# Spectra of v: even and odd combinations precomputed on GpSimd in place of accumulating matmul pairs, a smaller DFT table, and odd_part stored inside halves

A Trainium2 kernel in raw Bass, reviewed for correctness before it was run.

## The reference

~~~python
import numpy as np
import jax
import jax.numpy as jnp
def _softmax(x, axis=-1):
    return jax.nn.softmax(x, axis=axis)
def _gelu(x):
    return jax.nn.gelu(x, approximate=True)
def _silu(x):
    return jax.nn.silu(x)
def _sigmoid(x):
    return jax.nn.sigmoid(x)
def _layernorm(x, axis=-1, eps=1e-05):
    m = jnp.mean(x, axis=axis, keepdims=True)
    v = jnp.var(x, axis=axis, keepdims=True)
    return (x - m) / jnp.sqrt(v + eps)
def _scatter_add(tgt, idx, src, axis=0):
    return tgt.at[idx].add(src)
def _segment_sum(src, seg, n):
    return jax.ops.segment_sum(src, seg, n)
kernel_name = 'mk_flamingo_gated_d1_seqx_r2_bb7289'
def setup_inputs(seed: int=0):
    np.random.seed(seed)
    _w = jnp.asarray
    def _rec_inputs():
        import jax
        import jax.numpy as jnp
        _rk = jax.random.key(seed)
        x = -0.000125 + 0.9999 * jax.random.normal(jax.random.fold_in(_rk, 1), (8, 512, 2048), jnp.float32)
        _lenS = 512 - jax.random.randint(jax.random.fold_in(_rk, 7), (8,), 0, max(1, 512 // 4) + 1, jnp.int32)
        _lenS2 = 512 - jax.random.randint(jax.random.fold_in(_rk, 8), (8,), 0, max(1, 512 // 4) + 1, jnp.int32)
        _ctx_4096P = jax.random.normal(jax.random.fold_in(_rk, 11), (8, 16, 2048), jnp.float32)
        _ctx_4096c = jax.random.dirichlet(jax.random.fold_in(_rk, 511), 0.3 * jnp.ones((16,), jnp.float32), (8, 512))
        _ctx_4096t = jnp.einsum('bsk,bkd->bsd', _ctx_4096c, _ctx_4096P)
        _ctx_4096t = _ctx_4096t * jax.lax.rsqrt(jnp.mean(jnp.square(_ctx_4096t)) + 1e-12) * 0.953939
        ctx_4096 = -1.52775e-05 + 0.999936 * (_ctx_4096t + 0.3 * jax.random.normal(jax.random.fold_in(_rk, 611), (8, 512, 2048), jnp.float32))
        _g = jax.random.normal(jax.random.fold_in(_rk, 9001), (2, 1), jnp.float32)
        _g = jnp.sign(_g) * jnp.maximum(jnp.abs(_g), 1.0) + (_g == 0) * 1.0
        g_xattn = _g[0]
        g_ffn = _g[1]
        return (x, ctx_4096, g_xattn, g_ffn)
    x, ctx_4096, g_xattn, g_ffn = _rec_inputs()
    def _L0_xattn_setup():
        import jax, jax.numpy as jnp
        import numpy as np
        H = 8
        C = 2
        def _autocorrelation(Q, K, V):
            B, L, D = Q.shape
            d = D // H
            q = Q.reshape(B, L, H, d).transpose(0, 2, 1, 3)
            k = K.reshape(B, L, H, d).transpose(0, 2, 1, 3)
            v = V.reshape(B, L, H, d).transpose(0, 2, 1, 3)
            qf = jnp.fft.fft(q, axis=2)
            kf = jnp.fft.fft(k, axis=2)
            corr = jnp.fft.ifft(qf * jnp.conj(kf), axis=2).real
            topk = int(C * np.log(L))
            w, idx = jax.lax.top_k(corr.transpose(0, 1, 3, 2), topk)
            w = jax.nn.softmax(w, axis=-1)
            pos = jnp.arange(L)[:, None]
            out = jnp.zeros_like(v)
            for i in range(topk):
                g = jnp.minimum(idx[:, :, None, :, i] + pos, L - 1)
                out = out + w[:, :, None, :, i] * jnp.take_along_axis(v, g, axis=2)
            return out.transpose(0, 2, 1, 3).reshape(B, L, D)
        key = jax.random.key(seed)
        k1, k2, k3 = jax.random.split(key, 3)
        B, L, D = (16, 256, 2048)
        Q = jax.random.normal(k1, (B, L, D), dtype=jnp.float32)
        K = jax.random.normal(k2, (B, L, D), dtype=jnp.float32)
        V = jax.random.normal(k3, (B, L, D), dtype=jnp.float32)
        return {'Q': Q, 'K': K, 'V': V}
    _L0_xattn_all = _L0_xattn_setup()
    _L0_xattn_in = {k: v for k, v in _L0_xattn_all.items() if k in ()}
    del _L0_xattn_all
    def _L0_ffn_setup():
        import jax, jax.numpy as jnp
        import numpy as np
        B, S, D, O, E, R = (4, 1024, 2048, 2048, 8, 16)
        SCALING = 32.0 / 16.0
        MAX_THRESHOLD = 0.125
        key = jax.random.key(seed)
        ks = jax.random.split(key, 8)
        return {'x': jax.random.normal(ks[0], (B, S, D), jnp.float32), 'W_base': jax.random.normal(ks[1], (O, D), jnp.float32) * (1.0 / np.sqrt(D)), 'b_base': jax.random.normal(ks[2], (O,), jnp.float32) * 0.02, 'W_gate': jax.random.normal(ks[3], (E, D), jnp.float32) * (1.0 / np.sqrt(D)), 'W_thr': jax.random.normal(ks[4], (D,), jnp.float32) * (1.0 / np.sqrt(D)), 'b_thr': jax.random.normal(ks[5], (1,), jnp.float32) * 0.02, 'A_w': jax.random.normal(ks[6], (E, R, D), jnp.float32) * (1.0 / np.sqrt(D)), 'B_w': jax.random.normal(ks[7], (E, O, R), jnp.float32) * (1.0 / np.sqrt(R))}
    _L0_ffn_all = _L0_ffn_setup()
    _L0_ffn_in = {k: v for k, v in _L0_ffn_all.items() if k in ('W_base', 'b_base', 'W_gate', 'W_thr', 'b_thr', 'A_w', 'B_w')}
    del _L0_ffn_all
    return {'x': x, 'ctx_4096': ctx_4096, 'g_xattn': g_xattn, 'g_ffn': g_ffn, 'L0_ffn_W_base': _L0_ffn_in['W_base'], 'L0_ffn_b_base': _L0_ffn_in['b_base'], 'L0_ffn_W_gate': _L0_ffn_in['W_gate'], 'L0_ffn_W_thr': _L0_ffn_in['W_thr'], 'L0_ffn_b_thr': _L0_ffn_in['b_thr'], 'L0_ffn_A_w': _L0_ffn_in['A_w'], 'L0_ffn_B_w': _L0_ffn_in['B_w']}
def reference(x, ctx_4096, g_xattn, g_ffn, L0_ffn_W_base, L0_ffn_b_base, L0_ffn_W_gate, L0_ffn_W_thr, L0_ffn_b_thr, L0_ffn_A_w, L0_ffn_B_w):
    import jax
    import jax.numpy as jnp
    def _L0_xattn_ref(Q, K, V):
        import jax, jax.numpy as jnp
        import numpy as np
        H = 8
        C = 2
        def _autocorrelation(Q, K, V):
            B, L, D = Q.shape
            d = D // H
            q = Q.reshape(B, L, H, d).transpose(0, 2, 1, 3)
            k = K.reshape(B, L, H, d).transpose(0, 2, 1, 3)
            v = V.reshape(B, L, H, d).transpose(0, 2, 1, 3)
            qf = jnp.fft.fft(q, axis=2)
            kf = jnp.fft.fft(k, axis=2)
            corr = jnp.fft.ifft(qf * jnp.conj(kf), axis=2).real
            topk = int(C * np.log(L))
            w, idx = jax.lax.top_k(corr.transpose(0, 1, 3, 2), topk)
            w = jax.nn.softmax(w, axis=-1)
            pos = jnp.arange(L)[:, None]
            out = jnp.zeros_like(v)
            for i in range(topk):
                g = jnp.minimum(idx[:, :, None, :, i] + pos, L - 1)
                out = out + w[:, :, None, :, i] * jnp.take_along_axis(v, g, axis=2)
            return out.transpose(0, 2, 1, 3).reshape(B, L, D)
        return _autocorrelation(Q, K, V)
    def _L0_ffn_ref(x, W_base, b_base, W_gate, W_thr, b_thr, A_w, B_w):
        import jax, jax.numpy as jnp
        import numpy as np
        B, S, D, O, E, R = (4, 1024, 2048, 2048, 8, 16)
        SCALING = 32.0 / 16.0
        MAX_THRESHOLD = 0.125
        base = jnp.einsum('bsd,od->bso', x, W_base) + b_base
        xf = x.reshape(-1, D)
        gate = jax.nn.softmax(xf @ W_gate.T, axis=-1)
        thr = jax.nn.sigmoid(xf @ W_thr + b_thr[0]) * MAX_THRESHOLD
        adapted = gate - thr[:, None]
        selected = (adapted >= 0).astype(x.dtype)
        w = adapted * selected
        wsum = jnp.sum(w, axis=-1, keepdims=True)
        wsum = jnp.where(wsum == 0, jnp.ones_like(wsum), wsum)
        w = w / wsum
        h = jnp.einsum('nd,erd->ner', xf, A_w)
        moe = jnp.einsum('ner,ne,eor->no', h, w, B_w) * SCALING
        return base + moe.reshape(base.shape)
    x = x + jnp.tanh(g_xattn[0]) * _L0_xattn_ref(_layernorm(x, axis=-1), ctx_4096, ctx_4096)
    x = x + jnp.tanh(g_ffn[0]) * _L0_ffn_ref(_layernorm(x, axis=-1), L0_ffn_W_base, L0_ffn_b_base, L0_ffn_W_gate, L0_ffn_W_thr, L0_ffn_b_thr, L0_ffn_A_w, L0_ffn_B_w)
    return x
_drawn_inputs = setup_inputs
def setup_inputs(seed=0):
    import zlib
    import numpy as np
    out = dict(_drawn_inputs(seed))
    spreads = {}
    factors = {'L0_ffn_b_base': 5.933}
    for name, (base, spread) in spreads.items():
        noise = np.random.default_rng([zlib.crc32(name.encode()), seed]).standard_normal(out[name].shape)
        drawn = base * np.exp(spread * noise) if base else spread * noise
        out[name] = jnp.asarray(drawn.astype(out[name].dtype))
    for name, factor in factors.items():
        out[name] = (out[name] * factor).astype(out[name].dtype)
    return out
~~~

## The kernel before

This version passed the check below.

Parts that the change does not touch are left out, as marked.

~~~python
import concourse.bass as bass
from concourse import mybir
from contextlib import ExitStack
import numpy as np
B, L, D = 8, 512, 2048
C = 512
HALF = L // 2
NCH = D // C
STEPS = B * NCH
CT = C // 128
TT = L // 128
TOPK = int(2 * np.log(L))
EPS = 1e-5
ROWS = B * L // 128
E, R = 8, 16
KD = D // 128
NG = E * R + E + 1
SCALING = 2.0
MAX_THRESHOLD = 0.125
N_SCALE, W_SCALE = 16.0, 64.0
ER, OR, EI, OI = range(4)
Q_COLS, W_COLS, V_COLS, P_COLS, O_COLS = 4 * 2 * 128, 4 * 2 * 128, 6 * 128, 4 * HALF, 4 * 128
Q_AT, W_AT = 0, Q_COLS
V_AT = W_AT + W_COLS
P_AT = V_AT + V_COLS
O_AT = P_AT + P_COLS
I_AT = O_AT + O_COLS
def dft_tables():
    g = np.arange(128)[None, :].astype(np.float64)
    even, odd, half = 2 * np.pi * 2 * g / L, 2 * np.pi * (2 * g + 1) / L, np.pi
    def forward(at):
        at = at[:, None]
        ei = -np.sin(even * at)
        return np.cos(even * at), np.cos(odd * at), ei, -np.sin(odd * at)
    t = np.arange(HALF).astype(np.float64)
    q = np.stack(forward(t - 127.5))
    q[EI, :, 0] = -np.sin(half * (t - 127.5))
    w = np.stack(forward(t))
    w[EI, :, 0] = np.cos(half * t)
    m = 112 - 16 * (np.arange(128) // 16) + np.arange(128) % 16 + 0.5
    v = np.stack(forward(m))
    v[EI, :, 0] = -np.sin(half * m)
    v = np.concatenate([v, -v[OR:OR + 1], -v[OI:OI + 1]])
    def by_block(a, rows):
        return a.reshape(a.shape[0], rows, 128, 128).transpose(2, 0, 1, 3).reshape(128, -1)
    p = np.stack([np.cos(even.T * t), np.cos(odd.T * t), -np.sin(even.T * t), -np.sin(odd.T * t)], axis=1) * 2 / L
    p[0, ER] /= 2
    p[0, EI] = np.cos(half * t) / L
    o = np.stack([np.cos(even.T * m), np.cos(odd.T * m), np.sin(even.T * m), np.sin(odd.T * m)], axis=1) * 2 / L
    o[0, ER] /= 2
    o[0, EI] = -np.sin(half * m) / L
    parts = [by_block(q, 2), by_block(w, 2), by_block(v, 1), p.reshape(128, -1), o.reshape(128, -1), np.eye(128)]
    return (np.concatenate(parts, axis=1).astype(np.float32),)
def newton(dve, step, done, sqrt_done, sqrt_n, var, std, tmp, mean, scale, bias, factor):
    ALU = mybir.AluOpType
# ... lines 56 to 61 left out
    dve.wait_ge(step, done + 3)
    dve.tensor_scalar(tmp[:, :], tmp[:, :], -0.5 * factor, 1.5 * factor, ALU.mult, ALU.add).then_inc(step, 1)
    dve.wait_ge(step, done + 4)
    dve.tensor_tensor(scale[:, :], scale[:, :], tmp[:, :], ALU.mult).then_inc(step, 1)
# ... lines 66 to 68 left out
def flamingo_kernel(nc, x, ctx_v, g_xattn, g_ffn, w_base, b_base, w_gate, w_thr, b_thr, a_w, b_w,
                    tables, out):
    f32, f16 = mybir.dt.float32, mybir.dt.float16
    ALU, ACT, AX = mybir.AluOpType, mybir.ActivationFunctionType, mybir.AxisListType
    ds = bass.ds
    x2 = nc.dram_tensor("x2_scratch", (B, L, D), f32, kind="Internal").ap()
# ... lines 75 to 84 left out
    with whole:
        def sem(name):
            return whole.enter_context(nc.semaphore(name))
        def keep(name, shape, dt=f32):
            return whole.enter_context(nc.sbuf_tensor(name, shape, dt))
# ... lines 90 to 92 left out
        gate_neg = keep("gate_neg", [128, 1])
        norm = keep("norm", [128, D])
        banks = whole.enter_context(nc.psum_tensor("bank", [128, 8, 512], f32))
        bank = [banks[:, n, :] for n in range(8)]
        b_loaded = sem("b_loaded")
        ident_loaded, gates_loaded, gates_ready = sem("ident_loaded"), sem("gates_loaded"), sem("gates_ready")
        with ExitStack() as s:
            def sb(name, shape, dt=f32):
                return s.enter_context(nc.sbuf_tensor(name, shape, dt))
            table = sb("table", [128, I_AT])
            q_tab = table[:, Q_AT:W_AT].rearrange("p (a j g) -> p a j g", a=4, j=2)
            w_tab = table[:, W_AT:V_AT].rearrange("p (a j g) -> p a j g", a=4, j=2)
            v_tab = table[:, V_AT:P_AT].rearrange("p (a g) -> p a g", a=6)
            p_tab = table[:, P_AT:O_AT].rearrange("p (a q) -> p a q", a=4)
            o_tab = table[:, O_AT:I_AT].rearrange("p (a q) -> p a q", a=4)
            xt = sb("xt", [128, TT, C])
            qf = sb("qf", [128, TT, C])
            vt = sb("vt", [128, 4, C])
            v_sym = sb("v_sym", [128, 4, C])
            v_last = sb("v_last", [128, 1, C])
            spec_v1 = sb("spec_v1", [128, 2, 5, C])
            spec_v = sb("spec_v", [128, 2, 5, C])
            prod_a = sb("prod_a", [128, 4, C])
            prod_b = sb("prod_b", [128, 4, C])
            odd_part = sb("odd_part", [128, CT, HALF])
            halves = sb("halves", [128, CT, C])
            corr = sb("corr", [128, CT, C])
            top = sb("top", [128, CT, 16])
            neg_max, w_sum, w_inv = sb("neg_max", [128, CT]), sb("w_sum", [128, CT]), sb("w_inv", [128, CT])
            wt = sb("wt", [128, TT, C])
            spec_o = sb("spec_o", [128, 2, 4, C])
            term = sb("term", [128, 4, 2, C])
            ei_scale = sb("ei_scale", [128, 1])
            xres = sb("xres", [128, 2, 2, 2, C])
            xstat = sb("xstat", [128, TT, C])
            x_stats = sb("x_stats", [128, TT, NCH, 6])
            mv, var, std, tmp = sb("mv", [128, TT, 2]), sb("var", [128, TT]), sb("std", [128, TT]), sb("tmp", [128, TT])
            ln1_scale, ln1_bias = sb("ln1_scale", [128, TT]), sb("ln1_bias", [128, TT])
            v_dc = sb("v_dc", [1, 2, 1, C])
            early = [prod_a[:, :, :], halves[:, :, :], corr[:, :, :], wt[:, :, :]]
            table_loaded = sem("table_loaded")
            ei_scale_set = sem("ei_scale_set")
            x_loaded, v_loaded, v_last_loaded = sem("x_loaded"), sem("v_loaded"), sem("v_last_loaded")
            res_loaded, x2_stored = [sem("res_loaded0"), sem("res_loaded1")], [sem("x2_stored0"), sem("x2_stored1")]
            dc_loaded = [sem("dc_loaded0"), sem("dc_loaded1")]
            early_loaded = [sem(f"early_loaded{n}") for n in range(NCH)]
            xstat_loaded, xstat_used = sem("xstat_loaded"), sem("xstat_used")
            ln1_var, ln1_sqrt, ln1_ready = sem("ln1_var"), sem("ln1_sqrt"), sem("ln1_ready")
            mv_made, ln1_step = sem("mv_made"), sem("ln1_step")
            x_normed, q_folded, v_symmed, v_shifted = sem("x_normed"), sem("q_folded"), sem("v_symmed"), sem("v_shifted")
            q_made, q_used, v_made, v_copied = sem("q_made"), sem("q_used"), sem("v_made"), sem("v_copied")
            prod_made, corr_made, odd_copied, corr_split = (sem("prod_made"), sem("corr_made"), sem("odd_copied"),
                                                            sem("corr_split"))
            max_step, top_ready, exp_made, w_made, w_scaled = (sem("max_step"), sem("top_ready"), sem("exp_made"),
                                                               sem("w_made"), sem("w_scaled"))
            w_turned, w_copied, wspec_made = sem("w_turned"), sem("w_copied"), sem("wspec_made")
            term_made, term_added, dc_added, out_made = (sem("term_made"), sem("term_added"), sem("dc_added"),
                                                         sem("out_made"))
            cos_added, sine_added = sem("cos_added"), sem("sine_added")
            block = s.enter_context(nc.Block())
            LOOP, TURN = (2, STEPS - 6), NCH
            def least(i):
                return i if isinstance(i, int) else LOOP[0]
            def most(i):
                return i if isinstance(i, int) else LOOP[1] - 1
            def steps(eng, step):
                for i in range(LOOP[0]):
                    step(i, i % 2, i % NCH)
                with eng.Fori(0, (LOOP[1] - LOOP[0]) // TURN) as m:
                    for u in range(LOOP[0], LOOP[0] + TURN):
                        step(TURN * m + u, u % 2, u % NCH)
                for i in range(LOOP[1], STEPS + 1):
                    step(i, i % 2, i % NCH)
            def X(par):
                return banks[:, 4 * par:4 * par + 4, :]
            def pair(four, n):
                return four[:, 2 * n:2 * n + 2, :]
            @block.sync
            def _(sp):
                def load_v(i):
                    if least(i) >= 1:
                        sp.wait_ge(v_symmed, 2 * i)
                    b, c = i // NCH, (i % NCH) * C
                    sp.nop(nofuse=True)
# ... lines 177 to 180 left out
                def load_v_last(i):
                    if least(i) >= 1:
                        sp.wait_ge(v_shifted, i)
                    b, c = i // NCH, (i % NCH) * C
                    sp.nop(nofuse=True)
# ... lines 186 to 225 left out
                load_v_last(0)
                sp.dma_start(table[:, :], tables[:, 0:I_AT]).then_inc(table_loaded, 16)
                for n in range(NCH):
                    sp.dma_start(early[n], x_t[0, :, :, n * C:(n + 1) * C]).then_inc(early_loaded[n], 16)
# ... lines 230 to 243 left out
                def step(i, par, phase):
# ... lines 245 to 248 left out
                    if i + 1 < STEPS:
                        load_dc(i + 1, 1 - par)
                    if i + NCH + 2 < STEPS:
                        load_stats(i + NCH + 2)
                    if i + 2 < STEPS:
                        load_x(i + 2)
                    if i + 3 < STEPS:
                        load_v(i + 3)
                    if i >= 1:
                        store(i - 1, 1 - par)
                for i in range(STEPS + 1):
                    step(i, i % 2, i % NCH)
                for par in range(2):
                    sp.wait_ge(x2_stored[par], 160 * (STEPS // 2))
            @block.tensor
            def _(pe):
                def v_spectra(n, four):
                    real, imag = pair(four, 0), pair(four, 1)
                    if least(n) >= 2:
                        pe.wait_ge(term_made, 12 * (n - 2) + 10)
                    pe.wait_ge(v_shifted, n + 1)
                    pe.matmul(real[:, 0, :], v_tab[:, ER, :], v_sym[:, 1, :], start=True, stop=True)
                    pe.matmul(real[:, 1, :], v_tab[:, OR, :], v_sym[:, 1, :], start=True, stop=True).then_inc(v_made, 1)
                    if least(n) >= 2:
                        pe.wait_ge(term_made, 12 * (n - 2) + 12)
                    pe.wait_ge(v_symmed, 2 * (n + 1))
                    pe.matmul(imag[:, 0, :], v_tab[:, EI, :], v_sym[:, 3, :], start=True, stop=True)
                    pe.matmul(imag[:, 1, :], v_tab[:, OI, :], v_sym[:, 3, :], start=True, stop=True).then_inc(v_made, 1)
                    pe.wait_ge(v_copied, 4 * n + 1)
                    pe.matmul(real[:, 0, :], v_tab[:, ER, :], v_sym[:, 0, :], start=True, stop=False)
                    pe.matmul(real[:, 0, :], v_tab[:, ER, :], v_sym[:, 1, :], start=False, stop=True)
                    pe.matmul(real[:, 1, :], v_tab[:, OR, :], v_sym[:, 0, :], start=True, stop=False)
                    pe.matmul(real[:, 1, :], v_tab[:, 4, :], v_sym[:, 1, :], start=False, stop=True).then_inc(v_made, 1)
                    pe.wait_ge(v_copied, 4 * n + 2)
                    pe.matmul(imag[:, 0, :], v_tab[:, EI, :], v_sym[:, 2, :], start=True, stop=False)
                    pe.matmul(imag[:, 0, :], v_tab[:, EI, :], v_sym[:, 3, :], start=False, stop=True)
                    pe.matmul(imag[:, 1, :], v_tab[:, OI, :], v_sym[:, 2, :], start=True, stop=False)
                    pe.matmul(imag[:, 1, :], v_tab[:, 5, :], v_sym[:, 3, :], start=False, stop=True).then_inc(v_made, 1)
                def q_spectra(i, four):
                    pe.wait_ge(q_folded, 2 * (i + 1))
                    for half in range(2):
                        pe.wait_ge(v_copied, 4 * i + 3 + half)
                        for row in range(2):
                            for j in range(2):
                                mm = pe.matmul(pair(four, half)[:, row, :], q_tab[:, 2 * half + row, j, :],
                                               qf[:, 2 * row + j, :], start=(j == 0), stop=(j == 1))
                        mm.then_inc(q_made, 1)
                def turn_w(c, four):
                    for y in range(2):
                        if least(c) >= 1:
                            pe.wait_ge(sine_added, 4 * (c - 1) + 2 * (y + 1))
                        for ct in range(CT):
                            if y == 0:
                                pe.wait_ge(w_scaled, 4 * c + ct + 1)
                            for k in range(2):
                                j = 2 * y + k
                                mm = pe.transpose(pair(four, y)[:, k, ct * 128:(ct + 1) * 128],
                                                  corr[:, ct, j * 128:(j + 1) * 128], ident[:, :])
                        mm.then_inc(w_turned, 1)
                def w_spectra(c, mine, other):
                    for y in range(2):
                        for half in range(2):
# ... lines 311 to 322 left out
                            mm.then_inc(wspec_made, 1)
                def correlate(i, four):
                    pe.wait_ge(prod_made, 2 * (i + 1))
                    for ct in range(CT):
# ... lines 327 to 334 left out
                    mm.then_inc(corr_made, 1)
                def out_tiles(c, four, h):
                    if most(c) + 1 < STEPS:
                        pe.wait_ge(corr_split, 2 * (c + 2))
                    pe.wait_ge(term_added, 8 * c + (4 if h == 1 else 8))
                    to = pair(four, 1 - h)
# ... lines 341 to 365 left out
            def _(act):
                def normalise(i):
                    act.wait_ge(x_loaded, 16 * (i + 1))
                    act.wait_ge(ln1_ready, i // NCH + 1)
                    for t in range(TT):
                        act.activation(xt[:, t, :], xt[:, t, :], ACT.Identity, bias=ln1_bias[:, t:t + 1],
                                       scale=ln1_scale[:, t:t + 1]).then_inc(x_normed, 1)
                def copy_v(n, par, four, whole_v):
                    real, imag = pair(four, 0), pair(four, 1)
                    spec = (spec_v if whole_v else spec_v1)[:, par]
                    first = 4 * n + 2 * whole_v
                    if not whole_v and least(n) >= 2:
                        act.wait_ge(term_made, 12 * (n - 1))
                    act.wait_ge(v_made, first + 1)
                    act.activation(spec[:, 0:2, :], real[:, 0:1, :].to_broadcast([128, 2, C]), ACT.Copy)
                    act.activation(spec[:, 2, :], real[:, 1, :], ACT.Copy).then_inc(v_copied, 1)
                    act.wait_ge(v_made, first + 2)
                    act.activation(spec[:, 3, :], imag[:, 0, :], ACT.Copy, scale=ei_scale[:, :])
                    act.activation(spec[:, 4, :], imag[:, 1, :], ACT.Copy)
                    act.wait_ge(v_copied, first + 1)
                    act.activation(spec[0:1, 0, :], imag[0:1, 0, :], ACT.Copy).then_inc(v_copied, 1)
                def copy_w(c, four):
                    if least(c) >= 1:
                        act.wait_ge(wspec_made, 4 * c)
                    for y in range(2):
                        act.wait_ge(w_turned, 2 * c + y + 1)
                        act.activation(wt[:, 2 * y:2 * y + 2, :], pair(four, y), ACT.Copy).then_inc(w_copied, 1)
                def copy_odd(i, four):
                    if least(i) >= 1:
                        act.wait_ge(corr_split, 2 * i)
                    act.wait_ge(corr_made, i + 1)
                    act.activation(odd_part[:, :, :], four[:, :, HALF:C], ACT.Copy).then_inc(odd_copied, 1)
                def exponentials(i):
                    act.wait_ge(top_ready, 1 + 4 * i)
                    for ct in range(CT):
                        act.activation(halves[:, ct, :], corr[:, ct, :], ACT.Exp, bias=neg_max[:, ct:ct + 1])\
                           .then_inc(exp_made, 1)
                def scale_w(i):
                    act.wait_ge(top_ready, 4 * (i + 1))
                    for ct in range(CT):
                        act.activation(corr[:, ct, :], corr[:, ct, :], ACT.Copy, scale=w_inv[:, ct:ct + 1])\
                           .then_inc(w_scaled, 1)
                def deviation(b):
                    act.wait_ge(ln1_var, b + 1)
                    act.activation(std[:, :], var[:, :], ACT.Sqrt).then_inc(ln1_sqrt, 1)
                act.wait_ge(ei_scale_set, 2)
                copy_v(0, 0, X(0), False)
                copy_v(0, 0, X(0), True)
                deviation(0)
                normalise(0)
                act.wait_ge(gates_loaded, 32)
                act.activation(gates[:, :], gates_raw[:, :], ACT.Tanh).then_inc(gates_ready, 1)
                act.wait_ge(gates_ready, 1)
                act.activation(gate_neg[:, :], gates[:, 0:1], ACT.Copy, scale=-1.0).then_inc(gates_ready, 1)
                act.wait_ge(gates_ready, 2)
                def step(i, par, phase):
# ... lines 422 to 440 left out
            def _(dve):
                def shift_v(n):
                    dve.wait_ge(v_last_loaded, 16 * (n + 1))
                    dve.wait_ge(v_symmed, 2 * n + 1)
                    dve.scalar_tensor_tensor(out=v_sym[:, 0:2, :], in0=v_last[:, :, :].to_broadcast([128, 2, C]), scalar=-2.0,
                                             in1=v_sym[:, 0:2, :], op0=ALU.mult, op1=ALU.add).then_inc(v_shifted, 1)
                def q_times_k(i, par, four):
                    k = spec_v[:, par]
                    real, imag = pair(four, 0), pair(four, 1)
# ... lines 450 to 453 left out
                    dve.tensor_tensor(prod_a[:, 0:2, :], real, k[:, 1:3, :], ALU.mult)
                    dve.tensor_tensor(prod_b[:, 2:4, :], real, k[:, 3:5, :], ALU.mult).then_inc(q_used, 1)
                    dve.wait_ge(q_made, 2 * i + 2)
                    dve.tensor_tensor(prod_b[:, 0:2, :], imag, k[:, 3:5, :], ALU.mult)
                    dve.tensor_tensor(prod_a[:, 2:4, :], imag, k[:, 0:3:2, :], ALU.mult).then_inc(q_used, 1)
                def w_times_v(c, par, mine, other, y):
                    v, v1 = spec_v[:, par], spec_v1[:, par]
                    o0r, o0i, o1r, o1i = spec_o[:, 0, 0:2, :], spec_o[:, 0, 2:4, :], spec_o[:, 1, 0:2, :], spec_o[:, 1, 2:4, :]
                    if y == 0:
# ... lines 463 to 466 left out
                        dve.wait_ge(wspec_made, 4 * c + 1)
                        dve.tensor_tensor(o0r, real, v[:, 1:3, :], ALU.mult).then_inc(term_made, 1)
                        dve.tensor_tensor(term[:, 0], real, v[:, 3:5, :], ALU.mult).then_inc(term_made, 1)
                        dve.tensor_tensor(o1r, real, v1[:, 1:3, :], ALU.mult).then_inc(term_made, 1)
                        dve.tensor_tensor(term[:, 1], real, v1[:, 3:5, :], ALU.mult).then_inc(term_made, 1)
                        dve.wait_ge(dc_loaded[par], 16 * (c // 2 + 1))
                        dve.wait_ge(term_made, 12 * c + 3)
                        dve.scalar_tensor_tensor(out=spec_o[0:1, :, 0, :], in0=v_dc[:, par, :, :].to_broadcast([1, 2, C]), scalar=float(L),
                                                 in1=spec_o[0:1, :, 0, :], op0=ALU.mult, op1=ALU.add).then_inc(dc_added, 1)
                        dve.wait_ge(wspec_made, 4 * c + 2)
                        dve.tensor_tensor(term[:, 2], imag, v[:, 3:5, :], ALU.mult).then_inc(term_made, 1)
                        dve.tensor_tensor(o0i, imag, v[:, 0:3:2, :], ALU.mult).then_inc(term_made, 1)
                        dve.tensor_tensor(term[:, 3], imag, v1[:, 3:5, :], ALU.mult).then_inc(term_made, 1)
                        dve.tensor_tensor(o1i, imag, v1[:, 0:3:2, :], ALU.mult).then_inc(term_made, 1)
                    else:
                        real, imag = pair(other, 0), pair(other, 1)
                        dve.wait_ge(wspec_made, 4 * c + 3)
                        dve.wait_ge(term_added, 8 * c + 1)
                        dve.tensor_tensor(term[:, 2], real, v1[:, 1:3, :], ALU.mult).then_inc(term_made, 1)
                        dve.wait_ge(term_added, 8 * c + 2)
                        dve.tensor_tensor(term[:, 0], real, v1[:, 3:5, :], ALU.mult).then_inc(term_made, 1)
                        dve.wait_ge(wspec_made, 4 * c + 4)
                        dve.wait_ge(term_added, 8 * c + 3)
                        dve.tensor_tensor(term[:, 3], imag, v1[:, 3:5, :], ALU.mult).then_inc(term_made, 1)
                        dve.wait_ge(term_added, 8 * c + 4)
                        dve.tensor_tensor(term[:, 1], imag, v1[:, 0:3:2, :], ALU.mult).then_inc(term_made, 1)
                def largest(i, four):
                    if least(i) >= 1:
                        dve.wait_ge(w_turned, 2 * i)
                    dve.wait_ge(odd_copied, i + 1)
                    e = four[:, :, 0:HALF]
                    dve.tensor_tensor(corr[:, :, 0:HALF], e, odd_part[:, :, :], ALU.add).then_inc(corr_split, 1)
                    dve.tensor_tensor(corr[:, :, HALF:C], e, odd_part[:, :, :], ALU.subtract).then_inc(corr_split, 1)
                    base = 12 * i
                    dve.wait_ge(corr_split, 2 * (i + 1))
                    for ct in range(CT):
                        if ct == 0:
                            dve.nop(nofuse=True)
                        dve.max(top[:, ct, 0:8], corr[:, ct, :]).then_inc(max_step, 1)
                    dve.wait_ge(max_step, base + 4)
                    dve.tensor_scalar(neg_max[:, :], top[:, :, 0], -1.0, None, ALU.mult).then_inc(top_ready, 1)
                    for ct in range(CT):
                        dve.match_replace(prod_a[:, ct, :], top[:, ct, 0:8], corr[:, ct, :], -3.0e38)\
                           .then_inc(max_step, 1)
                    for ct in range(CT):
                        dve.wait_ge(max_step, base + 4 + ct + 1)
                        dve.nop(nofuse=True)
                        dve.max(top[:, ct, 8:16], prod_a[:, ct, :]).then_inc(max_step, 1)
                def select(i):
                    for ct in range(CT):
                        dve.wait_ge(max_step, 12 * i + 8 + ct + 1)
                        dve.wait_ge(exp_made, 4 * i + ct + 1)
                        dve.scalar_tensor_tensor(out=corr[:, ct, :], in0=corr[:, ct, :], scalar=top[:, ct, TOPK - 1:TOPK],
                                                 in1=halves[:, ct, :], op0=ALU.is_ge, op1=ALU.mult,
                                                 accum_out=w_sum[:, ct:ct + 1]).then_inc(w_made, 1)
                    dve.wait_ge(w_made, 4 * (i + 1))
                    dve.reciprocal(w_inv[:, :], w_sum[:, :]).then_inc(top_ready, 3)
                def residual(c, par, four):
                    dve.wait_ge(res_loaded[par], 160 * (c // 2 + 1))
                    for h in (1, 0):
# ... lines 527 to 530 left out
                    for n, h in enumerate((1, 0)):
                        dve.wait_ge(cos_added, 2 * c + n + 1)
                        for at, gate in enumerate((gates[:, 0:1], gate_neg[:, :])):
                            dve.scalar_tensor_tensor(out=xres[:, par, h, at, :], in0=pair(four, 1 - h)[:, 1, :], scalar=gate,
                                                     in1=xres[:, par, h, at, :], op0=ALU.mult, op1=ALU.add).then_inc(sine_added, 1)
                def take_stats(n, chunk, early_from=None):
                    if early_from is not None:
# ... lines 538 to 544 left out
                def variance(b):
# ... lines 546 to 550 left out
                    dve.wait_ge(mv_made, b + 1)
                    dve.tensor_scalar(var[:, :], mv[:, :, 1], EPS, None, ALU.add).then_inc(ln1_var, 1)
                def scales(b):
                    newton(dve, ln1_step, 6 * b, ln1_sqrt, b + 1, var, std, tmp, mv[:, :, 0], ln1_scale, ln1_bias, 1.0)
# ... lines 555 to 583 left out
                scales(0)
                dve.wait_ge(gates_ready, 2)
                take_stats(NCH, 0)
                steps(dve, step)
            @block.gpsimd
            def _(pool):
                def fold_v(n):
                    pool.wait_ge(v_loaded, 160 * (n + 1))
                    if least(n) >= 1:
                        pool.wait_ge(v_made, 4 * n)
                    pool.tensor_tensor(v_sym[:, 0:2, :], vt[:, 0:2, :], vt[:, 2:4, :], ALU.add).then_inc(v_symmed, 1)
                    pool.tensor_tensor(v_sym[:, 2:4, :], vt[:, 0:2, :], vt[:, 2:4, :], ALU.subtract).then_inc(v_symmed, 1)
                def fold_q(i):
                    if least(i) >= 1:
                        pool.wait_ge(q_made, 2 * i)
                    pool.wait_ge(x_normed, 4 * (i + 1))
                    pool.tensor_tensor(qf[:, 0:2, :], xt[:, 0:2, :], xt[:, 2:4, :], ALU.add).then_inc(q_folded, 1)
                    pool.tensor_tensor(qf[:, 2:4, :], xt[:, 0:2, :], xt[:, 2:4, :], ALU.subtract).then_inc(q_folded, 1)
                def sum_qk(i):
                    pool.wait_ge(q_used, 2 * (i + 1))
                    pool.tensor_tensor(prod_a[:, 0:2, :], prod_a[:, 0:2, :], prod_b[:, 0:2, :], ALU.add)\
                        .then_inc(prod_made, 1)
                    pool.tensor_tensor(prod_a[:, 2:4, :], prod_a[:, 2:4, :], prod_b[:, 2:4, :], ALU.subtract)\
                        .then_inc(prod_made, 1)
                def sum_wv(c):
                    o0r, o0i, o1r, o1i = spec_o[:, 0, 0:2, :], spec_o[:, 0, 2:4, :], spec_o[:, 1, 0:2, :], spec_o[:, 1, 2:4, :]
                    todo = [(o0r, ALU.add, 2, 5, 0), (o0i, ALU.subtract, 0, 6, 0), (o1r, ALU.add, 3, 7, 0),
                            (o1i, ALU.subtract, 1, 8, 0), (o0r, ALU.add, 2, 9, 1), (o0i, ALU.subtract, 0, 10, 2),
                            (o0r, ALU.add, 3, 11, 5), (o0i, ALU.add, 1, 12, 6)]
                    pool.wait_ge(dc_added, c + 1)
                    for to, sign, buffer, made, own in todo:
                        pool.wait_ge(term_made, 12 * c + made)
                        if own:
                            pool.wait_ge(term_added, 8 * c + own)
                        pool.tensor_tensor(to, to, term[:, buffer], sign).then_inc(term_added, 1)
                pool.memset(ei_scale[:, :], 1.0).then_inc(ei_scale_set, 1)
                pool.wait_ge(ei_scale_set, 1)
                pool.memset(ei_scale[0:1, :], 0.0).then_inc(ei_scale_set, 1)
                fold_v(0)
                fold_q(0)
                fold_v(1)
                def step(i, par, phase):
                    if most(i) < STEPS:
                        sum_qk(i)
                    if least(i) >= 1:
                        sum_wv(i - 1)
                    if most(i) + 1 < STEPS:
                        fold_q(i + 1)
                    if most(i) + 2 < STEPS:
                        fold_v(i + 2)
                steps(pool, step)
        with ExitStack() as s:
            def sb(name, shape, dt=f32):
                return s.enter_context(nc.sbuf_tensor(name, shape, dt))
            w_hi, w_lo = sb("w_hi", [128, KD, D], f16), sb("w_lo", [128, KD, D], f16)
            ag_hi, ag_lo = sb("ag_hi", [128, KD, NG], f16), sb("ag_lo", [128, KD, NG], f16)
            b_hi, b_lo = sb("b_hi", [128, D], f16), sb("b_lo", [128, D], f16)
# ... lines 641 to 658 left out
            NW = D // 128
            JOBS = NW + 3
            EARLY = 4
            DESCALE = 1.0 / (N_SCALE * W_SCALE)
# ... lines 663 to 688 left out
            FLOOP = (2, ROWS - 2)
# ... lines 690 to 701 left out
            with nc.Block() as block:
# ... lines 703 to 818 left out
                def _(act):
# ... lines 820 to 832 left out
                    def turned_hi(i):
                        if fleast(i) >= 1:
                            act.wait_ge(base_made, i)
                        for q in range(4):
                            act.wait_ge(turned, 4 * i + q + 1)
                            act.activation(nt_hi[:, 4 * q:4 * q + 4, :].rearrange("p k t -> p (k t)"),
                                           turn_bank[q % 2][:, :], ACT.Copy).then_inc(nt_hi_made, 1)
                    def gating(i):
                        act.wait_ge(logits_made, i + 1)
# ... lines 842 to 851 left out
                    def hw_hi(i):
                        if fleast(i) >= 1:
                            act.wait_ge(dense_made, 4 * i)
                        act.wait_ge(hw_turned, i + 1)
                        act.activation(hwt_hi[:, :], hw_bank[:, 0:128], ACT.Copy).then_inc(hwt_hi_made, 1)
                    def step(i, par):
                        gating(i)
# ... lines 859 to 869 left out
                def _(dve):
                    def weights_lo(first, last):
                        for g in range(first, last):
                            dve.wait_ge(wt_hi, g + 1)
                            dve.scalar_tensor_tensor(out=weight_target(g // 4, g % 4, 1), in0=weight_bank(g // 4, g % 4),
                                                     scalar=W_SCALE, in1=weight_target(g // 4, g % 4, 0), op0=ALU.mult,
                                                     op1=ALU.subtract).then_inc(wt_lo, 1)
                    def statistics(i, x2):
                        for q in range(NCH):
# ... lines 879 to 883 left out
                        dve.wait_ge(ln2_step, LN2_OPS * i + 2)
                        dve.tensor_scalar(var[:, :], mv[:, 1:2], EPS, None, ALU.add).then_inc(ln2_step, 1)
                        if fleast(i) >= 1:
                            dve.wait_ge(normed, i)
                        newton(dve, ln2_step, LN2_OPS * i + 3, ln2_sqrt, i + 1, var, std, tmp, mv[:, 0:1],
                               ln2_scale, ln2_bias, N_SCALE)
                    def turned_lo(i, first, last):
                        if first == 0 and fleast(i) >= 1:
                            dve.wait_ge(base_made, i)
                        for q in range(first, last):
                            dve.wait_ge(nt_hi_made, 4 * i + q + 1)
                            dve.tensor_tensor(nt_lo[:, 4 * q:4 * q + 4, :].rearrange("p k t -> p (k t)"),
                                              turn_bank[q % 2][:, :],
                                              nt_hi[:, 4 * q:4 * q + 4, :].rearrange("p k t -> p (k t)"),
                                              ALU.subtract).then_inc(nt_lo_made, 1)
                    def gating(i):
                        done = [0]
# ... lines 901 to 923 left out
                    def hw_lo(i):
                        if fleast(i) >= 1:
                            dve.wait_ge(dense_made, 4 * i)
                        dve.wait_ge(hwt_hi_made, i + 1)
                        dve.tensor_tensor(hwt_lo[:, :], hw_bank[:, 0:128], hwt_hi[:, :], ALU.subtract).then_inc(hwt_lo_made, 1)
                    def finish(i, par):
                        dve.wait_ge(bias_added, i + 1)
                        for o in range(4):
                            cols = slice(o * 512, (o + 1) * 512)
                            dve.wait_ge(dense_made, 4 * i + o + 1)
                            dve.scalar_tensor_tensor(out=row[:, par, cols], in0=dense[o][:, :], scalar=out_gate[:, :],
                                                     in1=row[:, par, cols], op0=ALU.mult, op1=ALU.add).then_inc(out_ready, 1)
                    def step(i, par):
                        gating(i)
# ... lines 938 to 957 left out
                @block.gpsimd
                def _(pool):
                    def step(i, par):
                        if fmost(i) == 0:
                            pool.wait_ge(x2_loaded[0], 16)
                        pool.wait_ge(normed, i + 1)
                        pool.tensor_tensor(row[:, par, :], row[:, par, :], bias[:, :], ALU.add).then_inc(bias_added, 1)
                    pool.wait_ge(bias_ready, 3)
                    tiles(pool, step)
_INS = ['x', 'ctx_4096', 'g_xattn', 'g_ffn', 'L0_ffn_W_base', 'L0_ffn_b_base', 'L0_ffn_W_gate', 'L0_ffn_W_thr',
        'L0_ffn_b_thr', 'L0_ffn_A_w', 'L0_ffn_B_w']
def kernel(**inputs):
# ... lines 970 to 973 left out
    for name, a in [(n, inputs[n]) for n in _INS] + list(zip(("tables",), dft_tables())):
        a = np.ascontiguousarray(a)
        arrays[f"in_{name}_dram"] = a
        args.append(nc.dram_tensor(f"in_{name}_dram", a.shape, mybir.dt.from_np(a.dtype), kind="ExternalInput").ap())
    out = nc.dram_tensor("out_0_dram", (B, L, D), mybir.dt.float32, kind="ExternalOutput").ap()
# ... lines 979 to 982 left out
~~~

## The change

The second pass of `v_spectra` spent eight matmuls on sums and differences of folded halves of v, and needed two negated table blocks for the differences. The change has GpSimd form these combinations once per step in a new `join_v`: differences go to `v_odd`, sums go in place into `v_sym` rows 0 and 2. Each output then needs one matmul, and the table shrinks from six v blocks to four. `odd_part` moves into the first half of `halves`, which pays for `v_odd`.

~~~diff
--- before.py
+++ after.py
@@ -18,9 +18,9 @@
 SCALING = 2.0
 MAX_THRESHOLD = 0.125
 N_SCALE, W_SCALE = 16.0, 64.0
 ER, OR, EI, OI = range(4)
-Q_COLS, W_COLS, V_COLS, P_COLS, O_COLS = 4 * 2 * 128, 4 * 2 * 128, 6 * 128, 4 * HALF, 4 * 128
+Q_COLS, W_COLS, V_COLS, P_COLS, O_COLS = 4 * 2 * 128, 4 * 2 * 128, 4 * 128, 4 * HALF, 4 * 128
 Q_AT, W_AT = 0, Q_COLS
 V_AT = W_AT + W_COLS
 P_AT = V_AT + V_COLS
 O_AT = P_AT + P_COLS
@@ -39,9 +39,8 @@
     w[EI, :, 0] = np.cos(half * t)
     m = 112 - 16 * (np.arange(128) // 16) + np.arange(128) % 16 + 0.5
     v = np.stack(forward(m))
     v[EI, :, 0] = -np.sin(half * m)
-    v = np.concatenate([v, -v[OR:OR + 1], -v[OI:OI + 1]])
     def by_block(a, rows):
         return a.reshape(a.shape[0], rows, 128, 128).transpose(2, 0, 1, 3).reshape(128, -1)
     p = np.stack([np.cos(even.T * t), np.cos(odd.T * t), -np.sin(even.T * t), -np.sin(odd.T * t)], axis=1) * 2 / L
     p[0, ER] /= 2
@@ -101,22 +100,23 @@
                 return s.enter_context(nc.sbuf_tensor(name, shape, dt))
             table = sb("table", [128, I_AT])
             q_tab = table[:, Q_AT:W_AT].rearrange("p (a j g) -> p a j g", a=4, j=2)
             w_tab = table[:, W_AT:V_AT].rearrange("p (a j g) -> p a j g", a=4, j=2)
-            v_tab = table[:, V_AT:P_AT].rearrange("p (a g) -> p a g", a=6)
+            v_tab = table[:, V_AT:P_AT].rearrange("p (a g) -> p a g", a=4)
             p_tab = table[:, P_AT:O_AT].rearrange("p (a q) -> p a q", a=4)
             o_tab = table[:, O_AT:I_AT].rearrange("p (a q) -> p a q", a=4)
             xt = sb("xt", [128, TT, C])
             qf = sb("qf", [128, TT, C])
             vt = sb("vt", [128, 4, C])
             v_sym = sb("v_sym", [128, 4, C])
+            v_odd = sb("v_odd", [128, 2, C])
             v_last = sb("v_last", [128, 1, C])
             spec_v1 = sb("spec_v1", [128, 2, 5, C])
             spec_v = sb("spec_v", [128, 2, 5, C])
             prod_a = sb("prod_a", [128, 4, C])
             prod_b = sb("prod_b", [128, 4, C])
-            odd_part = sb("odd_part", [128, CT, HALF])
             halves = sb("halves", [128, CT, C])
+            odd_part = halves[:, :, 0:HALF]
             corr = sb("corr", [128, CT, C])
             top = sb("top", [128, CT, 16])
             neg_max, w_sum, w_inv = sb("neg_max", [128, CT]), sb("w_sum", [128, CT]), sb("w_inv", [128, CT])
             wt = sb("wt", [128, TT, C])
@@ -139,8 +139,9 @@
             xstat_loaded, xstat_used = sem("xstat_loaded"), sem("xstat_used")
             ln1_var, ln1_sqrt, ln1_ready = sem("ln1_var"), sem("ln1_sqrt"), sem("ln1_ready")
             mv_made, ln1_step = sem("mv_made"), sem("ln1_step")
             x_normed, q_folded, v_symmed, v_shifted = sem("x_normed"), sem("q_folded"), sem("v_symmed"), sem("v_shifted")
+            v_joined = sem("v_joined")
             q_made, q_used, v_made, v_copied = sem("q_made"), sem("q_used"), sem("v_made"), sem("v_copied")
             prod_made, corr_made, odd_copied, corr_split = (sem("prod_made"), sem("corr_made"), sem("odd_copied"),
                                                             sem("corr_split"))
             max_step, top_ready, exp_made, w_made, w_scaled = (sem("max_step"), sem("top_ready"), sem("exp_made"),
@@ -270,21 +271,17 @@
                     pe.matmul(real[:, 0, :], v_tab[:, ER, :], v_sym[:, 1, :], start=True, stop=True)
                     pe.matmul(real[:, 1, :], v_tab[:, OR, :], v_sym[:, 1, :], start=True, stop=True).then_inc(v_made, 1)
                     if least(n) >= 2:
                         pe.wait_ge(term_made, 12 * (n - 2) + 12)
-                    pe.wait_ge(v_symmed, 2 * (n + 1))
                     pe.matmul(imag[:, 0, :], v_tab[:, EI, :], v_sym[:, 3, :], start=True, stop=True)
                     pe.matmul(imag[:, 1, :], v_tab[:, OI, :], v_sym[:, 3, :], start=True, stop=True).then_inc(v_made, 1)
                     pe.wait_ge(v_copied, 4 * n + 1)
-                    pe.matmul(real[:, 0, :], v_tab[:, ER, :], v_sym[:, 0, :], start=True, stop=False)
-                    pe.matmul(real[:, 0, :], v_tab[:, ER, :], v_sym[:, 1, :], start=False, stop=True)
-                    pe.matmul(real[:, 1, :], v_tab[:, OR, :], v_sym[:, 0, :], start=True, stop=False)
-                    pe.matmul(real[:, 1, :], v_tab[:, 4, :], v_sym[:, 1, :], start=False, stop=True).then_inc(v_made, 1)
+                    pe.wait_ge(v_joined, 2 * (n + 1))
+                    pe.matmul(real[:, 0, :], v_tab[:, ER, :], v_sym[:, 0, :], start=True, stop=True)
+                    pe.matmul(real[:, 1, :], v_tab[:, OR, :], v_odd[:, 0, :], start=True, stop=True).then_inc(v_made, 1)
                     pe.wait_ge(v_copied, 4 * n + 2)
-                    pe.matmul(imag[:, 0, :], v_tab[:, EI, :], v_sym[:, 2, :], start=True, stop=False)
-                    pe.matmul(imag[:, 0, :], v_tab[:, EI, :], v_sym[:, 3, :], start=False, stop=True)
-                    pe.matmul(imag[:, 1, :], v_tab[:, OI, :], v_sym[:, 2, :], start=True, stop=False)
-                    pe.matmul(imag[:, 1, :], v_tab[:, 5, :], v_sym[:, 3, :], start=False, stop=True).then_inc(v_made, 1)
+                    pe.matmul(imag[:, 0, :], v_tab[:, EI, :], v_sym[:, 2, :], start=True, stop=True)
+                    pe.matmul(imag[:, 1, :], v_tab[:, OI, :], v_odd[:, 1, :], start=True, stop=True).then_inc(v_made, 1)
                 def q_spectra(i, four):
                     pe.wait_ge(q_folded, 2 * (i + 1))
                     for half in range(2):
                         pe.wait_ge(v_copied, 4 * i + 3 + half)
@@ -393,9 +390,9 @@
                 def copy_odd(i, four):
                     if least(i) >= 1:
                         act.wait_ge(corr_split, 2 * i)
                     act.wait_ge(corr_made, i + 1)
-                    act.activation(odd_part[:, :, :], four[:, :, HALF:C], ACT.Copy).then_inc(odd_copied, 1)
+                    act.activation(odd_part, four[:, :, HALF:C], ACT.Copy).then_inc(odd_copied, 1)
                 def exponentials(i):
                     act.wait_ge(top_ready, 1 + 4 * i)
                     for ct in range(CT):
                         act.activation(halves[:, ct, :], corr[:, ct, :], ACT.Exp, bias=neg_max[:, ct:ct + 1])\
@@ -494,10 +491,10 @@
                     if least(i) >= 1:
                         dve.wait_ge(w_turned, 2 * i)
                     dve.wait_ge(odd_copied, i + 1)
                     e = four[:, :, 0:HALF]
-                    dve.tensor_tensor(corr[:, :, 0:HALF], e, odd_part[:, :, :], ALU.add).then_inc(corr_split, 1)
-                    dve.tensor_tensor(corr[:, :, HALF:C], e, odd_part[:, :, :], ALU.subtract).then_inc(corr_split, 1)
+                    dve.tensor_tensor(corr[:, :, 0:HALF], e, odd_part, ALU.add).then_inc(corr_split, 1)
+                    dve.tensor_tensor(corr[:, :, HALF:C], e, odd_part, ALU.subtract).then_inc(corr_split, 1)
                     base = 12 * i
                     dve.wait_ge(corr_split, 2 * (i + 1))
                     for ct in range(CT):
                         if ct == 0:
@@ -592,8 +589,14 @@
                     if least(n) >= 1:
                         pool.wait_ge(v_made, 4 * n)
                     pool.tensor_tensor(v_sym[:, 0:2, :], vt[:, 0:2, :], vt[:, 2:4, :], ALU.add).then_inc(v_symmed, 1)
                     pool.tensor_tensor(v_sym[:, 2:4, :], vt[:, 0:2, :], vt[:, 2:4, :], ALU.subtract).then_inc(v_symmed, 1)
+                def join_v(n):
+                    pool.wait_ge(v_shifted, n + 1)
+                    pool.wait_ge(v_symmed, 2 * (n + 1))
+                    pool.tensor_tensor(v_odd[:, :, :], v_sym[:, 0:4:2, :], v_sym[:, 1:4:2, :], ALU.subtract).then_inc(v_joined, 1)
+                    pool.wait_ge(v_joined, 2 * n + 1)
+                    pool.tensor_tensor(v_sym[:, 0:4:2, :], v_sym[:, 0:4:2, :], v_sym[:, 1:4:2, :], ALU.add).then_inc(v_joined, 1)
                 def fold_q(i):
                     if least(i) >= 1:
                         pool.wait_ge(q_made, 2 * i)
                     pool.wait_ge(x_normed, 4 * (i + 1))
@@ -619,13 +622,16 @@
                 pool.memset(ei_scale[:, :], 1.0).then_inc(ei_scale_set, 1)
                 pool.wait_ge(ei_scale_set, 1)
                 pool.memset(ei_scale[0:1, :], 0.0).then_inc(ei_scale_set, 1)
                 fold_v(0)
+                join_v(0)
                 fold_q(0)
                 fold_v(1)
                 def step(i, par, phase):
                     if most(i) < STEPS:
                         sum_qk(i)
+                    if most(i) + 1 < STEPS:
+                        join_v(i + 1)
                     if least(i) >= 1:
                         sum_wv(i - 1)
                     if most(i) + 1 < STEPS:
                         fold_q(i + 1)
~~~

## The check

The check is the build for the chip, then a run in the instruction-level simulator with its race detector on. The run must end, and the outputs must be finite and agree with the reference within bounds. The ways it can end:

A. it passes
B. a data race: two accesses to the same memory (SBUF, PSUM or DRAM) that nothing orders, a PSUM bank conflict among them
C. a semaphore race: a wait that different increments can meet, or an increment or clear that is not ordered with a wait and can change what the wait sees
D. deadlock or hang: instructions wait on each other for ever, whether the build finds the cycle, the simulator stops, or the run times out
E. NaN or inf turns up in an output or on the way
F. wrong values: finite, but they differ from the reference by more than the check allows
G. a read of memory that was never written or still holds another tile's data, or an access out of bounds
H. the build refuses the kernel: no space, an operand or instruction that the hardware rules do not allow, or a check of the builder such as low-precision accumulation
I. the chip stops the program with an error

## The review, before the run

**Algebra and shapes.** `v_odd` holds v0−v1 and v2−v3. After the in-place add, `v_sym` rows 0 and 2 hold v0+v1 and v2+v3. ER/EI times the sums and OR/OI times the differences equal the old accumulated pairs, so blocks 4 and 5 are not needed. `0:4:2` and `1:4:2` both select two rows. `V_COLS`, the rearrange with `a=4` and the deleted `np.concatenate` agree. Each matmul now has `start=True, stop=True` in its own bank. Only rounding changes.

**Space.** `v_odd` adds 4 KiB per partition. The old `odd_part` frees 4 KiB and the table frees 1 KiB.

**odd_part inside halves.**
- `copy_odd(i)` to the DVE reads is ordered by `odd_copied`.
- Those reads to `exponentials(i)` are ordered by `corr_split`, then `top_ready`.
- `select(i-1)` reads `halves` before its reciprocal raises `top_ready` to 4i. `scale_w(i-1)` waits for that on ScalarE, and should precede `copy_odd(i)`; that step body is not shown.
- The early x data in `halves` is consumed in the DVE prologue. `copy_odd(0)` follows `corr_made`, `prod_made`, `q_used` and so DVE step 0.

**v_odd and v_sym rows 0 and 2.** `join_v(n)` waits for `v_shifted` n+1 and `v_symmed` 2n+2. Its second instruction waits for its first through `v_joined` 2n+1. PE waits for `v_joined` 2(n+1) before the second pass. Reuse is covered because `fold_v(n)`, earlier on the same engine, waited for `v_made` 4n. The first pass reads only rows 1 and 3, which `join_v` does not write.

**Progress.** In the prologue, `join_v(0)` needs only `shift_v(0)`. That must precede `scales(0)`, because ScalarE runs `copy_v(0)` before `deviation(0)`. In step i, `join_v(i+1)` sits before `sum_wv(i-1)`. If DVE placed `shift_v(i+1)` after `w_times_v(i-1)` with y=1, which waits for `term_added`, the two engines would block each other. The DVE step is hidden. The position chosen for `join_v` suggests the shift comes earlier.

**v_sym row 3, the place that deserves least trust.** The diff deletes `pe.wait_ge(v_symmed, 2 * (n + 1))` ahead of the first-pass imag matmuls. Those still read `v_sym[:, 3, :]`. Row 3 is written by the second GpSimd instruction of `fold_v(n)`, whose increment takes `v_symmed` to 2n+2.

PE's remaining wait is `v_shifted` n+1. DVE raises that after `dve.wait_ge(v_symmed, 2 * n + 1)`, which covers only the first fold instruction, rows 0 and 1. The new `v_joined` wait would cover row 3, but it stands after these matmuls.

For n ≥ 2 a chain may rescue it. The real-half wait `term_made` 12(n−2)+10 implies `term_added` 8(n−2)+2. That comes from `sum_wv(n-2)`, which GpSimd runs in step n−1, after `fold_v(n)` in step n−2.

For n = 0 both `least(n) >= 2` guards are false. With n = 0, GpSimd issues the sum fold (`v_symmed`=1) and then the difference fold (`v_symmed`=2). DVE may shift at 1, and PE may go on at `v_shifted`=1. Nothing visible makes PE observe `v_symmed`=2 or any later GpSimd event before it reads row 3. The table load does not depend on GpSimd.

For n = 1 the order rests on whether `v_spectra(1)` follows `correlate(0)`, which waits for `prod_made`.

By time the values may still be right. The DVE shift is roughly 1.2 µs and the second fold a little over 2 µs, while two matmuls precede the read on PE. A happens-before detector does not accept such a margin. The Trainium skill (Architecture — The Big Picture) says engines run in parallel and synchronise only through semaphores, so the write and the read are unordered.

Chances: A 6%, B 82%, C 1%, D 6%, E 1%, F 2%, G 1%, H 1%, I 0%.

Forecast: B.

## The result

The version failed with a data race.

~~~text
RaceCondition: Single-core race (core 0)
READ(v_sym) without proper synchronization with prior op WRITE(v_sym) which is Pool instruction #9, but this READ is only synchronized with Pool instructions through #8.
Prior Instruction I-5099 :  PL TensorTensor out=[dt.float32@v_sym_set+1024:[[2048, 128], [1, 1024]]] in=[dt.float32@vt_set:[[2048, 128], [1, 1024]], dt.float32@vt_set+1024:[[2048, 128], [1, 1024]]] op=AluOpType.subtract  update:S[v_symmed]++1
Current Instruction I-1592 :  PE Matmult out=[dt.float32@bank_set+1024:[[4096, 128], [1, 512]]] in=[dt.float32@v_sym_set+1536:[[2048, 128], [1, 512]], dt.float32@table_set+2304:[[4096, 128], [1, 128]]] start_tensor_calc=True stop_tensor_calc=True tile_size=(128, 128) tile_position=(0, 0) 
~~~

## The repair

A later version passed the same check. Against the failing version:

~~~diff
--- before.py
+++ after.py
@@ -266,18 +266,19 @@
                 def v_spectra(n, four):
                     real, imag = pair(four, 0), pair(four, 1)
                     if least(n) >= 2:
                         pe.wait_ge(term_made, 12 * (n - 2) + 10)
                     pe.wait_ge(v_shifted, n + 1)
                     pe.matmul(real[:, 0, :], v_tab[:, ER, :], v_sym[:, 1, :], start=True, stop=True)
                     pe.matmul(real[:, 1, :], v_tab[:, OR, :], v_sym[:, 1, :], start=True, stop=True).then_inc(v_made, 1)
                     if least(n) >= 2:
                         pe.wait_ge(term_made, 12 * (n - 2) + 12)
+                    pe.wait_ge(v_symmed, 2 * (n + 1))
                     pe.matmul(imag[:, 0, :], v_tab[:, EI, :], v_sym[:, 3, :], start=True, stop=True)
                     pe.matmul(imag[:, 1, :], v_tab[:, OI, :], v_sym[:, 3, :], start=True, stop=True).then_inc(v_made, 1)
                     pe.wait_ge(v_copied, 4 * n + 1)
                     pe.wait_ge(v_joined, 2 * (n + 1))
                     pe.matmul(real[:, 0, :], v_tab[:, ER, :], v_sym[:, 0, :], start=True, stop=True)
                     pe.matmul(real[:, 1, :], v_tab[:, OR, :], v_odd[:, 0, :], start=True, stop=True).then_inc(v_made, 1)
                     pe.wait_ge(v_copied, 4 * n + 2)
                     pe.matmul(imag[:, 0, :], v_tab[:, EI, :], v_sym[:, 2, :], start=True, stop=True)
                     pe.matmul(imag[:, 1, :], v_tab[:, OI, :], v_odd[:, 1, :], start=True, stop=True).then_inc(v_made, 1)
~~~

## Why

**The fault.** The change deletes `pe.wait_ge(v_symmed, 2 * (n + 1))` from `v_spectra`. It adds `pe.wait_ge(v_joined, 2 * (n + 1))`, but only after the first-pass imag matmuls. Those two matmuls still read `v_sym[:, 3, :]`.

**The access pair.** The message names the write as a Pool subtract into `v_sym` at +1024, 1024 elements long, reading `vt`. With C = 512 that is rows 2 and 3, so it is the second instruction of `fold_v`:

`pool.tensor_tensor(v_sym[:, 2:4, :], vt[:, 0:2, :], vt[:, 2:4, :], ALU.subtract).then_inc(v_symmed, 1)`

The read is at +1536, which is row 3. Its weights are at table +2304. `V_AT` is 1024 + 1024 = 2048, so this is v block 2, `EI`. The second pass pairs `EI` with row 2, so the reader is the first-pass line `pe.matmul(imag[:, 0, :], v_tab[:, EI, :], v_sym[:, 3, :], start=True, stop=True)`.

**Why nothing orders them.**
1. `fold_v(n)` raises `v_symmed` to 2n+1 after rows 0 and 1, then to 2n+2 after rows 2 and 3.
2. `shift_v(n)` on DVE waits for `2 * n + 1` only, works on rows 0 and 1, and raises `v_shifted` to n+1.
3. PE waits for `v_shifted` n+1. That carries Pool's progress up to the first fold instruction and no further.

The message says the same: the write is Pool #9, and the read is synchronised only through #8. The two fold instructions are adjacent in the code.

**Which trips.** For n ≥ 2 the guarded wait on `term_made` 12(n−2)+10 leads through `term_added` 8(n−2)+2. `sum_wv(n-2)` raises that in Pool step n−1, after `fold_v(n)` in step n−2, so the read is ordered. That leaves n = 0 or n = 1, where the guards are false. The destination, bank offset 1024, is the imag half of `X(0)`. That fits n = 0, the bank set of `copy_v(0, 0, X(0), False)`. The PE step is left out, so the trip is not fully pinned.

**The repair.** It puts back one line, `pe.wait_ge(v_symmed, 2 * (n + 1))`, before the first-pass imag matmuls. In the code shown, only `fold_v` raises this semaphore. The value 2n+2 is reached only after the second fold of trip n. `fold_v(n+1)` cannot raise it further until `v_made` reaches 4(n+1), at the end of PE's second pass. The line is therefore a true ordering and a cure, not a silencing of the check.

**What is unrelated.** `join_v`, `v_odd`, the in-place sums, the smaller table and `odd_part` inside `halves` are all unchanged in the passing version. The `v_joined` wait is correct for the second pass. Since `join_v(n)` itself waits for `v_symmed` 2(n+1), moving that wait above the imag matmuls should also order the read (not run), at the cost of holding them back until the join is done.

**Not settled.** No run shows whether the values read in the failing version were wrong.

## On a chip

It could do harm on a chip: the Trainium skill's architecture page says engines run in parallel and synchronise only through semaphores, so PE may read row 3 before GpSimd has written it and form a wrong imaginary spectrum with no error. Whether it would happen turns on timing. The SBUF page makes the margin harder to judge: of a DVE instruction with two SBUF inputs, such as `shift_v`, and a GpSimd instruction that reads SBUF, the one that starts first blocks the other, so the second fold may be held back behind the shift, or the shift behind the fold; no chip run is shown.

## The review in hindsight

The review was right, in letter and in place. The deciding step was to ask what `v_shifted` really carries: "DVE raises that after `dve.wait_ge(v_symmed, 2 * n + 1)`, which covers only the first fold instruction, rows 0 and 1." It then noted that the `v_joined` wait "stands after these matmuls". Its chain through `term_made` and `term_added` rightly limited the hole to the first trips.

The remark "By time the values may still be right" is hedged, and no run tests it. Its own figures, a shift of about 1.2 µs against a fold of over 2 µs, leave only two matmuls to cover the gap, and it left out the port that the shift and the fold share, which could move the margin either way.

The deadlock doubt, that `join_v(i+1)` before `sum_wv(i-1)` might block, is closed by the repaired version, which keeps that position and passes.

## What to carry to other kernels

When a wait is removed because a later wait implies it, list every access between the old place and the new one and find what orders each. Of a third engine's work, a wait on an intermediate engine passes on only what that engine had itself waited for, directly or through others: a count of 2n+1 covers the first of two writes, not the second. Check the first trips separately, since guards such as `if least(n) >= 2` switch off waits that order the later trips by chance.
